# A change to a kernel

A Trainium2 kernel in Tile for eight cores. Each change is traced through the code before it is run; then its result is given, and at the end why.

## The inputs

From the reference program:

~~~python
kernel_name = 'mk_prb_d2_jaxref_r8_49ae02'
~~~

The reference program's inputs, by name, type and shape, before any split over the cores:

~~~text
L0_attn_x: bfloat16 [32, 256, 128]
L0_attn_W_qkv: bfloat16 [128, 384]
L0_attn_b_qkv: bfloat16 [384]
L0_attn_W_out: bfloat16 [128, 128]
L0_attn_b_out: bfloat16 [128]
L0_attn_rel_emb_k: bfloat16 [129, 8]
L0_attn_rel_emb_v: bfloat16 [129, 8]
L0_ffn_Wg: bfloat16 [16, 128]
L0_ffn_We_gate: bfloat16 [16, 64, 128]
L0_ffn_We_up: bfloat16 [16, 64, 128]
L0_ffn_We_down: bfloat16 [16, 128, 64]
L0_ffn_Ws_gate: bfloat16 [256, 128]
L0_ffn_Ws_up: bfloat16 [256, 128]
L0_ffn_Ws_down: bfloat16 [128, 256]
L0_ffn_Wsg: bfloat16 [1, 128]
L1_attn_q_w: bfloat16 [128, 128]
L1_attn_k_w: bfloat16 [128, 128]
L1_attn_v_w: bfloat16 [128, 128]
L1_attn_o_w: bfloat16 [128, 128]
L1_ffn_router_w: bfloat16 [16, 128]
L1_ffn_router_b: bfloat16 [16]
L1_ffn_w1: bfloat16 [16, 128, 512]
L1_ffn_b1: bfloat16 [16, 512]
L1_ffn_w2: bfloat16 [16, 512, 128]
L1_ffn_b2: bfloat16 [16, 128]
~~~

## The kernel

This version passes the check below. Parts that the changes do not touch are left out, as marked.

~~~python
import numpy as np
import ml_dtypes
import concourse.bass as bass
from concourse import mybir
BF = mybir.dt.bfloat16
F16 = mybir.dt.float16
F32 = mybir.dt.float32
I32 = mybir.dt.int32
U16 = mybir.dt.uint16
U32 = mybir.dt.uint32
ALU = mybir.AluOpType
ACT = mybir.ActivationFunctionType
AX = mybir.AxisListType
ET = mybir.EngineType
P = 128
NT = 8
TOK = 1024
NOV = 15
NJ = 16 + NOV
SLOTS = NJ * 128
ROW = 132
CAP = 1280.0
THR = 80.0
RS8 = float(1.0 / np.sqrt(8.0))
def input_shard_spec():
    return {"L0_attn_x": (("core_a", "core_b", "hbm"), None, None)}
def _bf(a):
    return np.asarray(a, np.float32).astype(ml_dtypes.bfloat16)
def _consts():
# ... lines 30 to 44 left out
    cb["sels"] = np.tile((p == 16)[:, None].astype(np.float32), (1, P))
# ... lines 46 to 76 left out
    cf["iota16"] = np.tile(np.arange(16.0), (P, 1))
    cf["iop"] = np.tile(p[:, None], (1, 16)).astype(np.float32)
    cf["e128"] = np.tile(np.arange(16.0) * 128, (P, 1))
    cf["j128"] = np.tile(np.arange(NOV) * 128.0, (P, 1))
    cf["tokk"] = 1024.0 * (p[:, None] + 128.0 * np.arange(NT)[None, :])
    cf["lt"] = np.tile((np.arange(8)[None, :] < np.arange(8)[:, None]).astype(np.float32).reshape(1, 64), (P, 1))
# ... lines 83 to 86 left out
    ch = np.tile(io.reshape(1, -1), (P, 1)).astype(np.float16)
    return cb, cf, ch
def body(tc, ins, out_ap, single=False, dbg=None):
    nc = tc.nc
    V, S, G, T, SY = nc.vector, nc.scalar, nc.gpsimd, nc.tensor, nc.sync
    def dump(name, ap):
        if dbg and name in dbg:
            SY.dma_start(out=dbg[name], in_=ap)
# ... lines 95 to 102 left out
    with es_:
        cp = es_.enter_context(tc.sbuf_pool(name="cp", bufs=1))
        wp = es_.enter_context(tc.sbuf_pool(name="wp", bufs=2))
        ptp = es_.enter_context(tc.sbuf_pool(name="ptp", bufs=6))
        psS = es_.enter_context(tc.psum_pool(name="psS", bufs=2))
        psM = es_.enter_context(tc.psum_pool(name="psM", bufs=4))
        mhalf = cp.tile([P, NT], F32, name="mhalf")
        G.memset(mhalf[:], -0.5)
        phalf = cp.tile([32, 4], F32, name="phalf")
        G.memset(phalf[:], 0.5)
        pwarm = cp.tile([32, 4], F32, name="pwarm")
        G.tensor_tensor(out=pwarm[:], in0=phalf[:], in1=phalf[:], op=ALU.pow)
        x = ins["L0_attn_x"]
        xs = cp.tile([P, NT, P], BF, name="xs")
# ... lines 117 to 119 left out
        cb = cp.tile([P, cb_np.shape[1]], BF, name="cb")
        cf = cp.tile([P, cf_np.shape[1]], F32, name="cf")
        ch = cp.tile([P, ch_np.shape[1]], F16, name="ch")
        na = cb_np.shape[1] - 1024 - 512 - 256
        S.dma_start(out=cb[:, 0:na], in_=cb_d[:, 0:na])
        S.dma_start(out=cf[:], in_=cf_d[:, :])
# ... lines 126 to 135 left out
        wqkv = cp.tile([P, 384], BF, name="wqkv")
        S.dma_start(out=wqkv[:], in_=ins["L0_attn_W_qkv"][:, :])
        bqkv = ins["L0_attn_b_qkv"]
        brow = cp.tile([1, 384], BF, name="brow")
        S.dma_start(out=brow[:], in_=bqkv[:].unsqueeze(0))
        bv = cp.tile([P, P], BF, name="bv")
        S.dma_start(out=bv[:], in_=bass.AP(bqkv, 256, [[0, P], [1, P]]))
        rwg = cp.tile([P, P], BF, name="rwg")
        V.memset(rwg[:], 0.0)
        S.dma_start(out=rwg[0:16, :], in_=ins["L0_ffn_Wg"][:, :])
        S.dma_start(out=rwg[16:17, :], in_=ins["L0_ffn_Wsg"][:, :])
        S.dma_start(out=rwg[32:48, :], in_=ins["L1_ffn_router_w"][:, :])
        pe2t = cp.tile([32, 2, 129, 8], BF, name="pe2t", tag="zm")
        petab, sqp = pe2t[:, 0], pe2t[:, 1]
        SY.dma_start(out=petab, in_=bass.AP(ins["L0_attn_rel_emb_k"], 0, [[0, 32], [8, 129], [1, 8]]))
        W0 = cp.tile([P, 6, 1280], BF, name="W0", tag="W0")
# ... lines 152 to 158 left out
        for nm in ("k", "v"):
            pad = nc.dram_tensor(f"pad_{nm}", [528, 8], BF)
# ... lines 161 to 165 left out
        uk = cp.tile([P, 4, 64], BF, name="uk")
        SY.dma_start(out=uk[:], in_=bass.AP(rtab["k"], 40, [[8, P], [1024, 4], [1, 64]]))
        uv = cp.tile([P, 384 * 8], BF, name="uv")
        SY.dma_start(out=uv[:], in_=bass.AP(rtab["v"], 40, [[8, P], [1, 3072]]))
        wout = cp.tile([P, P], BF, name="wout")
        SY.dma_start(out=wout[:], in_=ins["L0_attn_W_out"][:, :])
        rows = cp.tile([1, 128 + 16], BF, name="rows")
        SY.dma_start(out=rows[:, 0:128], in_=ins["L0_attn_b_out"][:].unsqueeze(0))
        SY.dma_start(out=rows[:, 128:144], in_=ins["L1_ffn_router_b"][:].unsqueeze(0))
        l1w = cp.tile([P, 4, P], BF, name="l1w")
# ... lines 176 to 179 left out
        pk = nc.dram_tensor("pk", [SLOTS, ROW], U16)
        zt = cp.tile([P, ROW], U16, name="zt")
        V.memset(zt[:], 0)
        zpk = SY.dma_start(out=pk[:, :].rearrange("(p a) d -> p a d", p=P), in_=zt[:].unsqueeze(1).broadcast_to([P, NJ, ROW]))
        b1s = cp.tile([16, 512], BF, name="b1s")
        SY.dma_start(out=b1s[:], in_=ins["L1_ffn_b1"][:, :])
        b1c = cp.tile([P, 4, NJ], F32, name="b1c")
        ohj = cp.tile([16, NOV], BF, name="ohj")
        b2m = cp.tile([16, P], BF, name="b2m")
        SY.dma_start(out=b2m[:], in_=ins["L1_ffn_b2"][:, :])
        junk = cp.tile([P, 512], BF, name="junk", tag="QT0")
        V.memset(junk[:], 0.0)
        def keep_warm(ps, n):
            for _ in range(n):
                T.matmul(ps, ident, cb[:, 0:512], start=True, stop=True)
        for _ in range(16):
            ps = psS.tile([P, 512], F32, name="S")
            T.matmul(ps[:], junk[:, 0:P], junk[:], start=True, stop=True)
        ln_last = {}
        def layernorm(src, tiles, hi, lo):
            n = len(tiles)
            st = wp.tile([P, n, 6], F32, name="st")
            mv = wp.tile([P, n, 2], F32, name="mv")
            rs = wp.tile([P, n], F32, name="rs")
            xf = wp.tile([P, n, P], F32, name="xf", tag="hh")
            def stats():
                for t in range(n):
                    V.bn_stats(out=st[:, t, :], in_=src[:, tiles[t], :])
                    V.bn_aggr(out=mv[:, t, :], in_=st[:, t, :])
                V.tensor_scalar(out=rs[:], in0=mv[:, :, 1], scalar1=1e-5, scalar2=None, op0=ALU.add)
                G.tensor_tensor(out=rs[:], in0=rs[:], in1=mhalf[:, 0:n], op=ALU.pow)
            def norm():
                for t in range(n):
                    V.tensor_scalar(out=xf[:, t, :], in0=src[:, tiles[t], :], scalar1=mv[:, t, 0:1], scalar2=rs[:, t:t + 1],
                                    op0=ALU.subtract, op1=ALU.mult)
                V.tensor_copy(out=hi, in_=xf[:])
                ln_last["i"] = V.tensor_tensor(out=lo, in0=xf[:], in1=hi, op=ALU.subtract).ins
            return [stats, norm]
        def transp(dst, srcs, eng="v"):
            n = len(srcs)
            ps = psM.tile([P, 1024], BF, name="mm")
            for k, s_ in enumerate(srcs):
                T.transpose(out=ps[:, k * P:(k + 1) * P], in_=s_, identity=ident)
            if eng == "v":
                V.tensor_copy(out=dst, in_=ps[:, 0:n * P] if len(dst.shape) == 2 else ps[:, 0:n * P].rearrange("p (t q) -> p t q", t=n))
            else:
                S.copy(out=dst, in_=ps[:, 0:n * P])
        def guard(sqs, pem, thr, name):
            nb_ = len(sqs)
            scl = cp.tile([P, 1], F32, name=name + "s")
            ncl = cp.tile([P, 1], F32, name=name + "n")
            nb = wp.tile([P, nb_ * 4, 32], BF, name="nb")
            r2 = wp.tile([32, nb_, 2], F32, name="r2")
            def norms():
                np_ = psM.tile([P, nb_ * 2, 2, 2, 16], F32, name="mm")
                for g in range(nb_):
                    for n in range(2):
                        for hf in range(2):
                            for b2 in range(2):
                                o = b2 * 256 + hf * P
                                T.matmul(np_[:, g * 2 + n, hf, b2, :], sqs[g][:, n, o:o + P], C["blk16"], start=True, stop=True)
                V.tensor_copy(out=nb[:], in_=np_[:].rearrange("p a b c d -> p (a b) (c d)"))
            def tmax():
                tp = psM.tile([32, nb_ * 4, P], BF, name="mm")
                for n in range(nb_ * 4):
                    T.transpose(out=tp[:, n, :], in_=nb[:, n, :], identity=ident)
                V.reduce_max(out=r2[:].rearrange("p g n -> p (g n)"), in_=tp[:].rearrange("p (n h) t -> p n (h t)", h=2), axis=AX.X)
                G.tensor_tensor(out=r2[:], in0=r2[:], in1=phalf[:, 0:2 * nb_].rearrange("p (g n) -> p g n", n=2), op=ALU.pow)
            def flag():
                ov = wp.tile([32, nb_], BF, name="ov")
                bd = wp.tile([32, nb_], F32, name="bd")
# ... lines 251 to 255 left out
                fp = psM.tile([P, 1], F32, name="mm")
# ... lines 257 to 261 left out
        def weave(units, fill):
            n, m = len(units), len(fill)
            for k, u in enumerate(units):
                u()
                for f in fill[k * m // n:(k + 1) * m // n]:
                    f()
        def merge(a, b):
            r = [((k + 0.5) / len(a), f) for k, f in enumerate(a)] + [((k + 0.5) / len(b), f) for k, f in enumerate(b)]
            return [f for _, f in sorted(r, key=lambda t: t[0])]
        def load_flag(flg):
            return nc.values_load(flg[0:1, 0:1], engines=[ET.PE, ET.Activation, ET.DVE], min_val=0, max_val=1,
                                  skip_runtime_bounds_check_because="0 or 1")
        def ctx_finish(cps, w, dst, scl):
            cT = wp.tile([P, 2 * P], BF, name="cT")
            cn = wp.tile([P, 2, 16, 8], BF, name="cn")
            def norm():
                rec = wp.tile([P, 2, 16, 1], F32, name="rec")
                V.reciprocal(out=rec[:], in_=cps()[:, :, :, 8:9])
                V.tensor_tensor(out=cn[:], in0=cps()[:, :, :, 0:8], in1=rec[:].broadcast_to([P, 2, 16, 8]), op=ALU.mult)
            def tr():
                transp(cT[:], [cn[:, k].rearrange("p h d -> p (h d)") for k in range(2)])
            def out():
                op = psM.tile([P, 2, P], F32, name="mm")
                for k in range(2):
                    T.matmul(op[:, k, :], cT[:, k * P:k * P + P], w, start=True, stop=True)
                V.scalar_tensor_tensor(out=dst, in0=op[:], scalar=scl[:, 0:1], in1=dst, op0=ALU.mult, op1=ALU.add)
            return [norm, tr, out]
        def burn(n):
            ps = psM.tile([P, 512], F32, name="mm")
            keep_warm(ps[:], n)
        hi = cp.tile([P, NT, P], BF, name="hi", tag="hi")
        lo = cp.tile([P, NT, P], BF, name="lo", tag="lo")
        hiT = cp.tile([P, TOK], BF, name="hiT", tag="hiT")
        loT = cp.tile([P, TOK], BF, name="loT", tag="loT")
# ... lines 296 to 301 left out
        wrep = cp.tile([P, 8, 2, 8, 8], BF, name="wrep", tag="wrep")
        brep = wp.tile([1, 8, 2, 8, 8], BF, name="brep", tag="hh")
# ... lines 304 to 306 left out
        rT = cp.tile([P, P], BF, name="rT")
        transp(rT[:], [rwg[:]])
        bp_ = psM.tile([P, 10], F32, name="mm")
# ... lines 310 to 313 left out
        bqk = cp.tile([P, 10], F32, name="bqk")
        V.tensor_copy(out=bqk[:], in_=bp_[:])
        V.tensor_scalar(out=bqk[:, 8:9], in0=bqk[:, 8:9], scalar1=RS8, scalar2=None, op0=ALU.mult)
        wbc = cp.tile([P, 2, TOK], BF, name="wbc", tag="wbc")
        lg = cp.tile([P, NT, 17], F32, name="lg")
        mx = cp.tile([P, NT, 8], F32, name="mx")
        dd = cp.tile([P, NT, 2], F32, name="dd")
        wxb = cp.tile([P, NT, 17], BF, name="wxb")
        wts = cp.tile([17, TOK], BF, name="wts")
        oh = cp.tile([P, NT, 16], F32, name="oh", tag="oh")
        o2 = cp.tile([P, NT, 16], F32, name="o2", tag="o2")
        def r0_logits():
            lgp = psM.tile([P, NT, 17], F32, name="mm")
# ... lines 327 to 338 left out
        def r0_weights():
            bc = lambda a: a.broadcast_to([P, NT, 16])
            w2nd = cp.tile([P, NT], F32, name="w2nd")
            V.tensor_scalar(out=w2nd[:], in0=dd[:, :, 0], scalar1=-0.5, scalar2=0.5, op0=ALU.mult, op1=ALU.add)
            V.tensor_tensor(out=oh[:], in0=oh[:], in1=bc(dd[:, :, 0:1]), op=ALU.mult)
            V.tensor_tensor(out=o2[:], in0=o2[:], in1=bc(w2nd[:].unsqueeze(2)), op=ALU.mult)
            V.tensor_scalar(out=wxb[:, :, 16], in0=dd[:, :, 1], scalar1=0.5, scalar2=0.5, op0=ALU.mult, op1=ALU.add)
            V.tensor_tensor(out=wxb[:, :, 0:16], in0=o2[:], in1=oh[:], op=ALU.add)
        def r0_tr():
            wtp = psM.tile([17, TOK], BF, name="mm")
            for t in range(NT):
                T.transpose(out=wtp[:, t * P:(t + 1) * P], in_=wxb[:, t, :], identity=ident)
            V.tensor_copy(out=wts[:], in_=wtp[:])
        def r0_spread(th, n):
            ps = psM.tile([P, 512], F32, name="mm")
            T.matmul(ps[:], C[("sele", "sels")[n]][0:17, :], wts[:, th * 512:th * 512 + 512], start=True, stop=True)
            S.copy(out=wbc[:, n, th * 512:th * 512 + 512], in_=ps[:])
        Qm = [cp.tile([P, 8, 512], BF, name=f"Qm{k}", tag=f"qk{k}") for k in range(2)]
        Qr = cp.tile([P, 2, 8, 2, 256], BF, name="Qr", tag="Qr")
        KT = [cp.tile([P, 512], BF, name=f"KT{k}") for k in range(2)]
        def v_tiles(l):
            v_ = [cp.tile([P, 4, 16, 9], BF, name=f"vx{l}{k}", tag=f"vx{k}") for k in range(2)]
            for k in range(2):
                G.memset(v_[k][:, :, :, 8:9], 1.0)
            return v_
        vx = v_tiles(0)
        sq0 = []
        QT = [cp.tile([P, 512], BF, name=f"QT{k}", tag=f"QT{k}") for k in range(2)]
        def q_nat0(th):
            hT = hiT[:, th * 512:th * 512 + 512]
            sq = wp.tile([P, 2, 512], BF, name="sq", tag="hh")
            for n, (dst, sc) in enumerate(((QT[th], RS8), (KT[th], 1.0))):
                ps = psM.tile([P, 512], F32, name="mm")
                T.matmul(ps[:], wqkv[:, n * P:n * P + P], hT, start=True, stop=True)
                S.activation(out=dst[:], in_=ps[:], func=ACT.Identity, scale=sc, bias=bqk[:, 8 + n:9 + n])
                S.activation(out=sq[:, n], in_=ps[:], func=ACT.Square, scale=sc, bias=bqk[:, 8 + n:9 + n])
            sq0.append(sq)
        def q_mask0(th, h):
            V.tensor_scalar(out=Qm[th][:, h, :], in0=QT[th][:], scalar1=C["mask8"][:, h:h + 1], scalar2=None, op0=ALU.mult)
        def q_rep0(th, h):
            ps = psM.tile([P, 512], F32, name="mm")
            T.matmul(ps[:], wrep[:, h].rearrange("p a b c -> p (a b c)"), hiT[:, th * 512:th * 512 + 512], start=True, stop=True)
            V.scalar_tensor_tensor(out=Qr[:, th, h].rearrange("p b (q r) -> p (b q) r", r=8),
                                   in0=ps[:].rearrange("p (q r) -> p q r", r=8), scalar=bqk[:, h:h + 1],
                                   in1=C["maskq"].unsqueeze(1).broadcast_to([P, 64, 8]), op0=ALU.add, op1=ALU.mult)
        def v_proj(dst, hT, w, th, bias):
            ps = psM.tile([P, 4, 16, 8], F32, name="mm")
            for t in range(4):
                tt = th * 4 + t
                T.matmul(ps[:, t, :, :].rearrange("p h d -> p (h d)"), hT[:, tt * P:(tt + 1) * P], w, start=True, stop=True)
            if bias is None:
                V.tensor_copy(out=dst[th][:, :, :, 0:8].rearrange("p t h d -> p (t h) d"), in_=ps[:].rearrange("p t h d -> p (t h) d"))
            else:
                V.tensor_tensor(out=dst[th][:, :, :, 0:8], in0=ps[:],
                                in1=bias.rearrange("p (h d) -> p h d", h=16).unsqueeze(1).broadcast_to([P, 4, 16, 8]), op=ALU.add)
        x1 = cp.tile([P, NT, P], F32, name="x1")
        G.tensor_copy(out=x1[:], in_=xs[:])
        hts = [cp.tile([P, 10, 512], BF, name=f"ht{k}", tag=f"w{k + 1}") for k in range(2)]
        def ffn_gate(th, c):
            ps = psS.tile([P, 2, 512], F32, name="S")
            for k in range(2):
                T.matmul(ps[:, k, :], gT[:, (c + k) * P:(c + k + 1) * P], hiT[:, th * 512:th * 512 + 512], start=True, stop=True)
            S.activation(out=hts[th][:, c:c + 2, :], in_=ps[:], func=ACT.Silu)
        def ffn_weight(th, c):
            sl = slice(th * 512, th * 512 + 512)
            (V if th == 0 else G).tensor_tensor(out=hts[th][:, c:c + 2, :], in0=hts[th][:, c:c + 2, :],
                                                in1=wbc[:, c // 8, sl].unsqueeze(1).broadcast_to([P, 2, 512]), op=ALU.mult)
        def ffn_up(th, c):
            ps = psM.tile([P, 512], F32, name="mm")
            T.matmul(ps[:], uT[:, c * P:(c + 1) * P], hiT[:, th * 512:th * 512 + 512], start=True, stop=True)
            V.tensor_tensor(out=hts[th][:, c, :], in0=ps[:], in1=hts[th][:, c, :], op=ALU.mult)
        def ffn_down(th):
            yp = psM.tile([P, 4, P], F32, name="mm")
            for t in range(4):
                T.matmul(yp[:, t, :], ones[0:1, :], rows[:, 0:128], start=True, stop=False)
                for c in range(10):
                    T.matmul(yp[:, t, :], hts[th][:, c, t * P:(t + 1) * P], dT[:, c * P:(c + 1) * P], start=False, stop=(c == 9))
            V.tensor_tensor(out=x1[:, th * 4:th * 4 + 4, :], in0=yp[:], in1=x1[:, th * 4:th * 4 + 4, :], op=ALU.add)
        def wtr(dst, src, st_):
            if st_ == 0:
                sl_ = [src[:, c * P:c * P + P] for c in range(10)]
            else:
                sl_ = [src[:, c:1024:8] for c in range(8)] + [src[:, 1024 + c:1280:2] for c in range(2)]
            return [lambda: transp(dst[:, 0:640], sl_[0:5], "v"), lambda: transp(dst[:, 640:1280], sl_[5:10], "v")]
# ... lines 423 to 426 left out
        S.activation(out=sqp, in_=petab, func=ACT.Square)
        pe2 = cp.tile([32, 129], F32, name="pe2")
        pem = cp.tile([32, 1], F32, name="pem")
        def pe_norm():
            with tc.issue_after(ln_last["i"]):
                V.reduce_sum(out=pe2[:], in_=sqp, axis=AX.X)
                V.reduce_max(out=pem[:], in_=pe2[:], axis=AX.X)
            G.tensor_tensor(out=pem[:], in0=pem[:], in1=phalf[:, 0:1], op=ALU.pow)
        pek = cp.tile([P, 512], BF, name="pek")
        ukr = cp.tile([P, 4, 2, 64], BF, name="ukr")
        def pe_tr():
            G.tensor_copy(out=ukr[:], in_=uk[:].unsqueeze(2).broadcast_to([P, 4, 2, 64]))
            transp(pek[:], [ukr[:, J].rearrange("p a b -> p (a b)") for J in range(4)])
        g0, gp0 = guard(sq0, pem[:, 0:1], THR, "g0")
        fl0 = cp.tile([P, 1], I32, name="fl0")
# ... lines 442 to 456 left out
        identf = cp.tile([P, P], F32, name="identf")
# ... lines 458 to 472 left out
        def l0_pt():
            return [ptp.tile([P, 2, 2, 8, P], BF, name=f"pt{k}", tag="pt") for k in range(2)]
        def l0_unit(pt, bp, qh, g, kh):
            st = psS.tile([P, 2, 2, 8, 32], F32, name="S")
            keep_warm(st[:, 0].rearrange("p a b c -> p (a b c)"), 1 if kh else 0)
            l0_scores(st, bp, 4 * qh + g, kh)
            S.activation(out=pt[kh][:, :, :, :, g * 32:g * 32 + 32].rearrange("p a b c q -> p (a b c) q"),
                         in_=st[:].rearrange("p a b c q -> p (a b c) q"), func=ACT.Exp, scale=g0[0][:, 0:1])
        def l0_safe(bp, qh):
            pt = l0_pt()
            for g in range(4):
                sf = ptp.tile([P, 2, 32, 32], F32, name="sf", tag="pt")
                for kh in range(2):
                    st = psS.tile([P, 2, 2, 8, 32], F32, name="S")
                    l0_scores(st, bp, 4 * qh + g, kh)
                    V.tensor_copy(out=sf[:, kh], in_=st[:].rearrange("p a b c q -> p (a b c) q"))
                for c in range(32):
                    tp = psM.tile([32, 2, P], F32, name="mm")
                    for kh in range(2):
                        T.transpose(out=tp[:, kh, :], in_=sf[:, kh, c, :], identity=identf[:])
                    nm = wp.tile([P, 1], F32, name="nm")
                    V.reduce_max(out=nm[0:32, :], in_=tp[:].rearrange("p a b -> p (a b)"), axis=AX.X, negate=True)
                    pq = wp.tile([P, 2, P], BF, name="pq")
                    S.activation(out=pq[0:32], in_=tp[:], func=ACT.Exp, bias=nm[0:32, 0:1])
                    tb = psM.tile([P, 2, 32], BF, name="mm")
# ... lines 498 to 502 left out
        def l0_fin(pt, bp, qh, scl):
            st_ = {}
            def z(g):
                if g == 0:
                    st_["zm"] = cp.tile([P, 2, 8, P], BF, name="zm", tag="zm")
                zp = psM.tile([P, 2, 8, 32], F32, name="mm")
                for q8 in range(4):
                    ql = g * 32 + q8 * 8
                    for kh in range(2):
                        c0 = 248 + 128 * kh - (qh * P + ql)
                        for ih in range(2):
                            T.matmul(zp[64 * ih:64 * ih + 64, :, :, q8 * 8:q8 * 8 + 8], uv[:, c0 * 8:c0 * 8 + 64],
                                     pt[kh][:, ih, :, :, ql:ql + 8], start=(kh == 0 and q8 == 0), stop=(kh == 1 and q8 == 3))
                V.tensor_tensor(out=st_["zm"][:, :, :, g * 32:g * 32 + 32], in0=zp[:], in1=C["maskz"].unsqueeze(1).unsqueeze(1).broadcast_to([P, 2, 8, 32]), op=ALU.mult)
            def pv(b2):
                if b2 == 0:
                    st_["cps"] = psM.tile([P, 2, 16, 9], F32, name="mm")
                cps = st_["cps"]
                for h in range(16):
                    for kh in range(2):
                        T.matmul(cps[:, b2, h, :], pt[kh][:, h // 8, b2, h % 8, :], vx[bp][:, 2 * b2 + kh, h, :],
                                 start=(kh == 0 and h == 0 and b2 == 0), stop=False)
                for h in range(8):
                    T.matmul(cps[:, b2, h:16:8, 0:8], st_["zm"][:, b2, h, :], C["e2"], start=False, stop=(h == 7 and b2 == 1))
            t0 = 4 * bp + qh
            return [lambda g=g: z(g) for g in range(4)] + [lambda b2=b2: pv(b2) for b2 in range(2)] + ctx_finish(lambda: st_["cps"], wout[:], x1[:, t0:t0 + 3:2, :], scl)
        hx = cp.tile([P, 2, NT, ROW], BF, name="hx", tag="wbc")
        lo1 = cp.tile([P, NT, P], BF, name="lo1", tag="lo")
        hiT1 = cp.tile([P, TOK], BF, name="hiT1", tag="hiT")
        loT1 = cp.tile([P, TOK], BF, name="loT1", tag="loT")
        l1p = cp.tile([P, 2, 16, 32], BF, name="l1p", tag="wrep")
# ... lines 534 to 536 left out
        qk1 = [cp.tile([P, 2, 4, 2, 256], BF, name=f"qk1{k}", tag=f"qk{k}") for k in range(2)]
        qx1, kx1 = [[t_[:, n] for t_ in qk1] for n in range(2)]
        vx1 = v_tiles(1)
        lg1 = cp.tile([P, NT, 16], F32, name="lg1")
        mx1 = cp.tile([P, NT, 8], F32, name="mx1")
        mi1 = cp.tile([P, NT, 8], U32, name="mi1")
        mif = cp.tile([P, NT, 2], F32, name="mif")
        oh1 = cp.tile([P, NT, 16], F32, name="oh1")
        oh2 = cp.tile([P, NT, 16], F32, name="oh2")
        am = cp.tile([P, NT, 16], BF, name="am")
        th1 = cp.tile([P, NT], F32, name="th1")
        tokf = hx[:, :, :, 128:130].bitcast(F32)
        def l1_pre(tiles):
            n = len(tiles)
            ts = slice(tiles[0], tiles[-1] + 1, tiles[1] - tiles[0])
            def logits():
                lgp = psM.tile([P, n, 16], F32, name="mm")
                for k, t in enumerate(tiles):
                    T.matmul(lgp[:, k, :], ones[0:1, :], rows[:, 128:144], start=True, stop=False)
                    T.matmul(lgp[:, k, :], hiT1[:, t * P:(t + 1) * P], rT[:, 32:48], start=False, stop=False)
                    T.matmul(lgp[:, k, :], loT1[:, t * P:(t + 1) * P], rT[:, 32:48], start=False, stop=True)
                V.tensor_copy(out=lg1[:, ts, :], in_=lgp[:])
            def top():
                for t in tiles:
                    V.max(out=mx1[:, t, :], in_=lg1[:, t, :])
                    V.max_index(out=mi1[:, t, :], in_max=mx1[:, t, :], in_values=lg1[:, t, :])
                V.tensor_copy(out=mif[:, ts, :], in_=mi1[:, ts, 0:2])
                i16 = C["iota16"].unsqueeze(1).broadcast_to([P, n, 16])
                V.tensor_tensor(out=oh1[:, ts, :], in0=i16, in1=mif[:, ts, 0:1].broadcast_to([P, n, 16]), op=ALU.is_equal)
                V.tensor_tensor(out=oh2[:, ts, :], in0=i16, in1=mif[:, ts, 1:2].broadcast_to([P, n, 16]), op=ALU.is_equal)
                V.tensor_tensor(out=am[:, ts, :], in0=oh1[:, ts, :], in1=oh2[:, ts, :], op=ALU.add)
                G.tensor_copy(out=hx[:, 1, ts, 0:P], in_=hx[:, 0, ts, 0:P])
# ... lines 569 to 572 left out
        def l1_proj(th, name):
            sq = wp.tile([P, 2, 512], BF, name="sq", tag="hh")
            hT = hiT1[:, th * 512:th * 512 + 512]
            def qk(hg, n):
                ps = psM.tile([P, 2, 256], F32, name="mm")
                T.matmul(ps[:].rearrange("p b q -> p (b q)"), l1p[:, n, 4 * hg:4 * hg + 4, :].rearrange("p a b -> p (a b)"), hT, start=True, stop=(n == 1))
                if n == 0:
                    T.matmul(ps[:], C["aqa"][0:18, hg * P:hg * P + P], C["aqf"][0:18, :].unsqueeze(1).broadcast_to([18, 2, 256]), start=False, stop=True)
                    S.copy(out=qx1[th][:, hg], in_=ps[:])
                else:
                    V.tensor_tensor(out=kx1[th][:, hg], in0=ps[:], in1=alik[:, hg, :].unsqueeze(1).broadcast_to([P, 2, 256]), op=ALU.add)
            def nat(n):
                ps = psM.tile([P, 512], F32, name="mm")
                T.matmul(ps[:], l1w[:, n, :], hT, start=True, stop=True)
                S.activation(out=sq[:, n], in_=ps[:], func=ACT.Square)
            sc8[th] = cp.tile([P, 1], F32, name=name + "x")
            def expscale():
                V.tensor_scalar(out=sc8[th][:], in0=g1[th][0][:], scalar1=RS8, scalar2=None, op0=ALU.mult)
# ... lines 591 to 594 left out
        def l1_unit(pa, pb, bp, b2, kh, qh, ip):
            st = psS.tile([P, 2, 4, P], F32, name="S")
# ... lines 597 to 613 left out
        def l1_units(pa, pb, bp):
            return [lambda b2=b2, kh=kh, qh=qh, ip=ip: l1_unit(pa, pb, bp, b2, kh, qh, ip)
                    for b2 in range(2) for (kh, qh) in ((0, 0), (0, 1), (1, 1)) for ip in range(2)]
        def l1_safe(pa, pb, bp, b2):
            b = 2 * bp + b2
            for qh in range(2):
                nk = qh + 1
                for h in range(16):
                    hg, i = h // 4, h % 4
                    r = slice(32 * i, 32 * i + 32)
                    sp_ = psM.tile([P, 2, P], F32, name="mm")
                    T.matmul(sp_[:, 0:nk, :].rearrange("p a b -> p (a b)"), qx1[bp][r, hg, b2, qh * P:qh * P + P], kx1[bp][r, hg, b2, 0:nk * P], start=True, stop=False)
                    T.matmul(sp_[:, qh, :], C["neg"], ident, start=False, stop=True)
                    nm = wp.tile([P, 1], F32, name="nm")
                    V.reduce_max(out=nm[:], in_=sp_[:, 0:nk, :].rearrange("p a b -> p (a b)"), axis=AX.X, negate=True)
                    V.tensor_scalar(out=nm[:], in0=nm[:], scalar1=RS8, scalar2=None, op0=ALU.mult)
                    pq = wp.tile([P, 2, P], BF, name="pq")
                    S.activation(out=pq[:, 0:nk], in_=sp_[:, 0:nk], func=ACT.Exp, bias=nm[:, 0:1], scale=RS8)
                    tb = psM.tile([P, 2, P], BF, name="mm")
# ... lines 633 to 636 left out
        x2h = cp.tile([P, NT, P], BF, name="x2h", tag="hi")
        x2l = cp.tile([P, NT, P], BF, name="x2l", tag="lo")
        def l1_fin(pa, pb, bp, b2, scl):
            b = 2 * bp + b2
            st_ = {}
            def pv(qh):
                if qh == 0:
                    st_["cps"] = psM.tile([P, 2, 16, 9], F32, name="mm")
                cps = st_["cps"]
                for h in range(16):
                    hg, i = h // 4, h % 4
                    for kh in range(qh + 1):
                        src = (pa[:, b2] if len(pa.shape) == 5 else pa) if qh == 0 else pb[b2][:, kh]
                        T.matmul(cps[:, qh, h, :], src[:, i, hg, :], vx1[bp][:, 2 * b2 + kh, h, :], start=(kh == 0 and h == 0 and qh == 0), stop=(kh == qh and h == 15 and qh == 1))
# ... lines 651 to 654 left out
        cnt = [cp.tile([P, 16], F32, name=f"cnt{k}") for k in range(2)]
        pos = cp.tile([P, NT, 16], F32, name="pos")
        zz = cp.tile([P, 16], F32, name="zz")
        V.memset(zz[:], 0.0)
        nov = [cp.tile([P, 16], F32, name=f"nov{k}") for k in range(2)]
        bend = [cp.tile([P, 16], F32, name=f"bend{k}") for k in range(2)]
        cofs = [cp.tile([P, 16], F32, name=f"cofs{k}") for k in range(2)]
        dofs = [cp.tile([P, 16], F32, name=f"dofs{k}") for k in range(2)]
        thr1 = cp.tile([P, 16], F32, name="thr1")
        padi = cp.tile([P, 16], I32, name="padi")
        slp = cp.tile([P, 2, 4, 16], F32, name="slp")
        tmp = cp.tile([P, 2, 2, 4, 16], F32, name="tmp")
        slf = cp.tile([P, 2, 2, 4], F32, name="slf")
        sli = [cp.tile([P, 2, 4], I32, name=f"sli{k}") for k in range(2)]
        slh = cp.tile([P, 2, 4], I32, name="slh")
        gt = cp.tile([P, 2, NT], F32, name="gt")
        ejf = cp.tile([P, NOV], F32, name="ejf")
        eji = cp.tile([P, NOV], I32, name="eji")
        cmp = cp.tile([P, NOV, 16], F32, name="cmp", tag="QT1")
        scat = []
        marks = {}
        def disp(th):
            a = 4 * th
            ts = slice(a, a + 4)
            def counts():
                pp = psM.tile([P, 5, 16], F32, name="mm")
                for k in range(5):
                    t = a + k
                    for u in range(t):
                        T.matmul(pp[:, k, :], ones, am[:, u, :], start=(u == 0), stop=(k == 4 and u == t - 1))
                    if k < 4:
                        T.matmul(pp[:, k, :], C["tri"], am[:, t, :], start=(t == 0), stop=True)
                V.tensor_copy(out=cnt[th][:], in_=pp[:, 4, :])
                V.tensor_copy(out=pos[:, ts, :], in_=pp[:, 0:4, :])
# ... lines 689 to 717 left out
                V.tensor_copy(out=si[:], in_=slf[:, 0])
                V.tensor_single_scalar(out=slh[:], in_=si[:], scalar=7, op=ALU.logical_shift_right)
                V.tensor_single_scalar(out=si[:], in_=si[:], scalar=127, op=ALU.bitwise_and)
                marks[th] = V.scalar_tensor_tensor(out=si[:], in0=si[:], scalar=float(NJ), in1=slh[:], op0=ALU.mult, op1=ALU.add).ins
                V.tensor_tensor(out=hx[:, :, ts, 128:130].bitcast(I32), in0=slf[:, 1].unsqueeze(3),
                                in1=C["tokk"][:, ts].unsqueeze(1).unsqueeze(3).broadcast_to([P, 2, 4, 1]), op=ALU.add)
            def gates():
                V.tensor_tensor(out=th1[:, ts], in0=mx1[:, ts, 0], in1=mx1[:, ts, 1], op=ALU.subtract)
                S.activation(out=th1[:, ts], in_=th1[:, ts], func=ACT.Tanh, scale=0.5)
                for s_ in range(2):
                    V.tensor_scalar(out=gt[:, s_, ts], in0=th1[:, ts], scalar1=0.5 - s_, scalar2=0.5, op0=ALU.mult, op1=ALU.add)
                V.tensor_copy(out=hx[:, :, ts, 130:132].bitcast(F32), in_=gt[:, :, ts].unsqueeze(3))
            def scatter():
                for t in range(a, a + 4):
                    for s_ in range(2):
                        bi = G.indirect_dma_start(out=pk[:, :], out_offset=bass.IndirectOffsetOnAxis(ap=sli[th][:, s_, t - a:t - a + 1], axis=0),
                                                  in_=hx[:, s_, t, :].bitcast(U16), in_offset=None, bounds_check=SLOTS - 1)
                        if scat:
                            tc.declare_no_dep(bi.ins, group="scatter", reason="distinct slots")
                        tc.add_to_no_dep_group("scatter", bi.ins)
                        scat.append(bi)
            return [gates, counts, alloc, slots, scatter]
        def exchange():
            if not single:
                every = cp.tile([P, 8, 16], F32, name="every")
                with tc.collective(replica_groups=[list(range(8))], shared_outs=[every[:]], sems=1) as cc:
                    (recv,) = cc.sems
                    cc.remote_dma_broadcast_einops(every[:], cnt[1][:], remote_sem=recv, repeat="R p f -> S p R f")
                    cc.wait_inc(recv, 16, acquire=[every[:]])
                return every
        def overflow():
            for k in range(2):
                V.tensor_tensor(out=cmp[:], in0=bend[k][:].unsqueeze(1).broadcast_to([P, NOV, 16]), in1=C["j128"].unsqueeze(2).broadcast_to([P, NOV, 16]), op=ALU.is_le)
                V.reduce_sum(out=ejf[:], in_=cmp[:], axis=AX.X)
                if k == 0:
                    V.tensor_copy(out=eji[:], in_=ejf[:])
                    V.tensor_single_scalar(out=eji[:], in_=eji[:], scalar=15, op=ALU.bitwise_and)
            V.tensor_tensor(out=ejf[:], in0=ejf[:], in1=eji[:], op=ALU.add)
            V.tensor_scalar(out=ejf[:], in0=ejf[:], scalar1=15.0, scalar2=None, op0=ALU.min)
            V.tensor_copy(out=eji[:], in_=ejf[:])
            ow1 = cp.tile([P, NOV, 512], BF, name="ow1", tag="W0")
            ow2 = cp.tile([P, NOV, 4, P], BF, name="ow2", tag="Qr")
            for j in range(NOV):
                ej = nc.values_load(eji[0:1, j:j + 1], engines=[ET.SP], min_val=0, max_val=15, skip_runtime_bounds_check_because="clamped to 15")
                SY.dma_start(out=ow1[:, j, :], in_=ins["L1_ffn_w1"][bass.ds(ej, 1), :, :].rearrange("e d f -> d (e f)"))
                SY.dma_start(out=ow2[:, j, :, :], in_=ins["L1_ffn_w2"][bass.ds(ej, 1), :, :].rearrange("e (c p) d -> p (e c) d", p=P))
            V.tensor_tensor(out=ohj[:], in0=ejf[0:16, :], in1=C["iop"][0:16, 0:NOV], op=ALU.is_equal)
            return ow1, ow2
        def b1_cols(a, b, rhs):
            ps = psM.tile([P, 4, 16], F32, name="mm")
            for c in range(4):
                T.matmul(ps[:, c, 0:b - a], b1s[:, c * P:c * P + P], rhs, start=True, stop=True)
            V.tensor_copy(out=b1c[:, :, a:b], in_=ps[:, :, 0:b - a])
        steps = [(0, 0), (0, 1), (1, 0), (1, 1)]
        fq = []
        for h in range(8):
            fq += [lambda h=h: q_mask0(1, h), lambda h=h: q_rep0(1, h)]
        fq.append(lambda: v_proj(vx, hiT, wqkv[:, 256:384], 1, bv[:]))
        f0 = load_flag(fl0)
        with tc.If(f0 > 0):
            for f in fq:
                f()
            for (bp, qh) in steps:
                for f in l0_fin(l0_safe(bp, qh), bp, qh, g0[1]):
                    f()
        pts, fins0 = {}, {}
        def units_of(n):
            bp, qh = steps[n]
            pts[n] = l0_pt()
            fins0[n] = l0_fin(pts[n], bp, qh, g0[0])
            return [lambda g=g, kh=kh: l0_unit(pts[n], bp, qh, g, kh) for g in range(4) for kh in range(2)]
        def run0(n, first, rest):
            u = units_of(n)
            prev = fins0[n - 1][3:] if n else []
            z = fins0[n][0:3]
            weave(u[0:4], merge(prev, first) if prev and first else prev + first)
            weave(u[4:8], merge(z, rest) if rest else z)
        g1 = [None, None]
        sc8 = [None, None]
        up = [[lambda c=c, th=th: ffn_up(th, c) for c in range(10)] for th in range(2)]
        mix = wtr(uT, uraw, 0) + merge(up[0], fq) + wtr(dT, draw, 1)
        run0(0, mix[0:13], mix[13:])
        run0(1, [lambda: ffn_down(0)] + up[1][0:5], up[1][5:10] + [lambda: ffn_down(1)])
        w1 = cp.tile([P, 16, 512], BF, name="w1", tag="w1")
        SY.dma_start(out=w1[:], in_=ins["L1_ffn_w1"][:, :, :].rearrange("e d f -> d e f"))
        w2 = cp.tile([P, 16, 4, P], BF, name="w2", tag="w2")
        SY.dma_start(out=w2[:], in_=ins["L1_ffn_w2"][:, :, :].rearrange("e (c p) d -> p e c d", p=P))
        l1_pre0, proj0 = l1_pre(range(4)), l1_proj(0, "g10")
        d0, d1 = disp(0), disp(1)
        pre1a, pre1b = l1_pre((4, 6)), l1_pre((5, 7))
        run0(2, [], l1_pre0[0:4])
        run0(3, l1_pre0[4:] + proj0[0:4] + [proj0[6]] + d0[0:2], d0[2:4] + proj0[4:6] + proj0[7:] + pre1a[0:2] + d0[4:])
        class Late(list):
            def __getitem__(self, k):
                while len(self) <= k:
                    self.append(ptp.tile([P, 2, 4, 4, P], BF, name=f"pb{len(self)}", tag="pt"))
                return list.__getitem__(self, k)
        def l1_tiles():
            return ptp.tile([P, 2, 4, 4, P], BF, name="pa", tag="pt"), Late()
        pa0, pb0 = l1_tiles()
        xg = ptp.tile([P, NJ, ROW], BF, name="xg", tag="pt")
        got = {}
        def late(name, f):
            def g():
                got[name] = f()
            return g
        def load_slots():
            pkv = pk[:, :].rearrange("(p j) d -> p j d", p=P)
            for (a, b) in ((0, 8), (8, 16), (16, 24), (24, NJ)):
                ld = G.dma_start(out=xg[:, a:b, :].bitcast(U16), in_=pkv[:, a:b, :])
                for bi in scat:
                    tc.add_manual_dep(ld.ins, bi.ins.name, mybir.DependencyInfo(mybir.DependencyClass.Sync, mybir.DependencyReason.DATA), reason="scatter")
        pj = l1_proj(1, "g11")
        f3 = fins0[3][3:]
        un = l1_units(pa0, pb0, 0)
        b = [lambda n=n: burn(n) if n else None for n in [0, 0, 0, 0, 0]]
        seq = [f3[0], f3[1], un[0], f3[2], b[0], un[1], f3[3], f3[4], b[1], f3[5], lambda: dump("x1", x1[:]), pre1b[0], un[2]] + pre1a[2:4] + [un[3], b[2], pre1b[1]] + pre1a[4:]
        seq += [un[4], pre1b[2], pj[0], pj[1], pre1b[3], un[5], b[3], pre1b[4], pj[2], pre1b[5], pj[3], un[6], b[4], pj[4], pj[5], d1[1], pj[6], pj[7], un[7], pj[8], pj[9], d1[2], un[8]]
        seq += [pj[10], pj[11], d1[3], un[9], pj[12], pj[13], d1[0], pj[14], un[10]]
        for f in seq:
            f()
        with tc.issue_after(marks[1]):
            for f in [d1[4], load_slots, late("every", exchange), late("ow", overflow)]:
                f()
        un[11]()
        every, (ow1, ow2) = got["every"], got["ow"]
        offs = cp.tile([P, 16], F32, name="offs")
        kept = cp.tile([P, NT, 16], F32, name="kept", tag="oh")
        gk = cp.tile([P, 2, NT], F32, name="gk")
        den = cp.tile([P, NT], F32, name="den")
        denh = cp.tile([P, NT], BF, name="denh")
        denl = cp.tile([P, NT], BF, name="denl")
        gm = cp.tile([P, NT, 16], BF, name="gm")
        gmT = cp.tile([16, 1024], BF, name="gmT", tag="loT")
        t31 = cp.tile([P, NJ], F32, name="t31")
        tmp8 = cp.tile([P, 2, NT, 16], F32, name="tmp8", tag="QT0")
        def capacity():
            if single:
                V.tensor_scalar(out=offs[:], in0=cnt[1][:], scalar1=0.0, scalar2=None, op0=ALU.mult)
            else:
                pid = nc.vector.partition_id()
                ltm = cp.tile([P, 8], F32, name="ltm")
                V.tensor_copy(out=ltm[:], in_=C["lt"][:, bass.ds(pid * 8, 8)])
                ev2 = cp.tile([P, 16, 8], F32, name="ev2", tag="o2")
                V.tensor_tensor(out=ev2[:], in0=every[:].rearrange("p r e -> p e r"), in1=ltm[:].unsqueeze(1).broadcast_to([P, 16, 8]), op=ALU.mult)
                V.reduce_sum(out=offs[:], in_=ev2[:], axis=AX.X)
            V.tensor_scalar(out=offs[:], in0=offs[:], scalar1=-1.0, scalar2=CAP, op0=ALU.mult, op1=ALU.add)
            V.tensor_copy(out=t31[:, 0:16], in_=offs[:])
            i15 = C["iota16"].unsqueeze(1).broadcast_to([P, NOV, 16])
            V.tensor_tensor(out=cmp[:], in0=i15, in1=ejf[:].unsqueeze(2).broadcast_to([P, NOV, 16]), op=ALU.is_equal)
            V.tensor_tensor(out=cmp[:], in0=cmp[:], in1=offs[:].unsqueeze(1).broadcast_to([P, NOV, 16]), op=ALU.mult)
            V.reduce_sum(out=t31[:, 16:NJ], in_=cmp[:], axis=AX.X)
        def gates_kept():
            V.tensor_tensor(out=kept[:], in0=pos[:], in1=b8(offs[:]), op=ALU.is_lt)
            V.tensor_tensor(out=tmp8[:, 0], in0=kept[:], in1=oh1[:], op=ALU.mult)
            V.tensor_tensor(out=tmp8[:, 1], in0=kept[:], in1=oh2[:], op=ALU.mult)
            V.reduce_sum(out=gk[:], in_=tmp8[:], axis=AX.X)
            V.tensor_tensor(out=gk[:], in0=gt[:], in1=gk[:], op=ALU.mult)
            V.tensor_tensor(out=den[:], in0=gk[:, 0, :], in1=gk[:, 1, :], op=ALU.add)
            V.tensor_scalar(out=den[:], in0=den[:], scalar1=1e-9, scalar2=None, op0=ALU.add)
            V.tensor_copy(out=denh[:], in_=den[:])
            V.tensor_tensor(out=denl[:], in0=den[:], in1=denh[:], op=ALU.subtract)
        def gates_spread():
            for s_, oh_ in enumerate((oh1, oh2)):
                V.tensor_tensor(out=tmp8[:, s_], in0=oh_[:], in1=gk[:, s_, :].unsqueeze(2).broadcast_to([P, NT, 16]), op=ALU.mult)
            V.tensor_tensor(out=gm[:], in0=tmp8[:, 0], in1=tmp8[:, 1], op=ALU.add)
        def gate_tr():
            gmp = psM.tile([16, 1024], BF, name="mm")
            for t in range(NT):
                T.transpose(out=gmp[:, t * P:(t + 1) * P], in_=gm[:, t, :], identity=ident)
            V.tensor_copy(out=gmT[:], in_=gmp[:])
        rden = cp.tile([P, 2, 4], F32, name="rden")
        def den_perm():
            dp = psM.tile([P, 2, 4], F32, name="mm")
            for half in range(2):
                for j in range(2):
                    for k, src in enumerate((denh, denl)):
                        T.matmul(dp[64 * half:64 * half + 64, j, :], ident[:, j:P:2], src[:, half:NT:2], start=(j == 0 and k == 0), stop=(j == 1 and k == 1))
            V.reciprocal(out=rden[:], in_=dp[:])
        b1_cols(0, 16, ident[0:16, 0:16])
        pa1, pb1 = l1_tiles()
        def slow1():
            fl1 = cp.tile([P, 1], I32, name="fl1")
            V.tensor_tensor(out=fl1[:], in0=g1[0][1][:], in1=g1[1][1][:], op=ALU.max)
            sa = cp.tile([P, 4, 4, P], BF, name="sa", tag="zm")
            sb = ptp.tile([P, 2, 4, 4, P], BF, name="sb", tag="pt")
            f1 = load_flag(fl1)
            with tc.If(f1 > 0):
                for bp in range(2):
                    for b2 in range(2):
                        l1_safe(sa, sb, bp, b2)
                        for f in l1_fin(sa, [sb, sb], bp, b2, g1[bp][1]):
                            f()
        fa, fb = [l1_fin(pa0, pb0, 0, b2, g1[0][0]) for b2 in range(2)]
        fill = {1: fa[0:2], 2: [fa[2]] + fb[0:2], 3: [fb[2], fa[3]], 4: [fb[3], fa[4]], 5: [fb[4]], 6: [capacity], 8: [lambda: b1_cols(16, NJ, ohj[:])]}
        for k, u in enumerate(l1_units(pa1, pb1, 1)):
            u()
            with tc.issue_after(units_done["PE"]):
                for f in fill.get(k, []):
                    f()
            if k == 5:
                slow1()
        xgT = ptp.tile([P, NJ, P], BF, name="xgT", tag="pt")
        tsl = cp.tile([P, NJ], F32, name="tsl")
        gsl = cp.tile([P, NJ], F32, name="gsl")
        esl = ptp.tile([P, NJ, P], BF, name="esl", tag="pt")
        def xg_tr(k):
            a, b = 8 * k, min(8 * k + 8, NJ)
            transp(xgT[:, a:b, :].rearrange("p j d -> p (j d)"), [xg[:, j, 0:P] for j in range(a, b)], "s" if k == 0 else "v")
        def decode(k):
            a, b = 8 * k, min(8 * k + 8, NJ)
            code = xg[:, a:b, 128:130].bitcast(I32)
            ci = wp.tile([P, 2, 8, 1], I32, name="ci")
            V.tensor_single_scalar(out=ci[:, 0, 0:b - a], in_=code, scalar=10, op=ALU.logical_shift_right)
            V.tensor_single_scalar(out=ci[:, 1, 0:b - a], in_=code, scalar=1023, op=ALU.bitwise_and)
            V.tensor_copy(out=tsl[:, a:b].unsqueeze(2), in_=ci[:, 0, 0:b - a])
            V.tensor_tensor(out=gsl[:, a:b].unsqueeze(2), in0=ci[:, 1, 0:b - a], in1=t31[:, a:b].unsqueeze(2), op=ALU.is_lt)
            V.tensor_tensor(out=gsl[:, a:b].unsqueeze(2), in0=gsl[:, a:b].unsqueeze(2), in1=xg[:, a:b, 130:132].bitcast(F32), op=ALU.mult)
        hhs = {}
        cut = 27
        pairs = [list(range(a, min(a + 2, cut))) for a in range(0, cut, 2)]
        npair = len(pairs)
        pairs += [list(range(a, min(a + 2, NJ))) for a in range(cut, NJ, 2)]
        def mlp_up(k_, hh=None):
            js = pairs[k_]
            ps = psS.tile([P, 2, 4, P], F32, name="S")
            for k, j in enumerate(js):
                for c in range(4):
                    w_ = w1[:, j, c * P:c * P + P] if j < 16 else ow1[:, j - 16, c * P:c * P + P]
                    T.matmul(ps[:, k, c, :], w_, xgT[:, j, :], start=(c == 0), stop=(c == 3))
            hh = hh or wp.tile([P, 2, 4, P], BF, name="hh")
            for k, j in enumerate(js):
                for c in range(4):
                    S.activation(out=hh[:, k, c, :], in_=ps[:, k, c, :], func=ACT.Gelu, bias=b1c[:, c, j:j + 1])
            hhs[k_] = hh
        with tc.issue_after(units_done["PE"]), tc.issue_after(units_done["DVE"]):
            xg_tr(0)
            mlp_up(0)
            mlp_up(1)
        with tc.issue_after(units_done["PE"]), tc.issue_after(units_done["DVE"]):
            decode(0)
            xg_tr(1)
            for k in range(2, 4):
                decode(k - 1)
                xg_tr(k)
            decode(3)
        def acc_tile():
            acc = psM.tile([P, 512], F32, name="mm")
            return acc[:].rearrange("p (b j d) -> p b j d", b=2, j=2)
        def acc_rest(av, hf):
            for half in range(2):
                for b2 in range(2):
                    for j in range(2):
                        for k, src in enumerate((x2h, x2l)):
                            T.matmul(av[64 * half:64 * half + 64, b2, j, :], ident[:, j:P:2], src[:, 2 * (2 * hf + b2) + half, :],
                                     start=False, stop=False)
            for n in range(3):
                acc_b2(av, hf, n)
        def acc_b2(av, hf, n):
            b2, j = n // 2, n % 2
            o = (2 * hf + b2) * 256 + j
            T.matmul(av[:, b2, j, :], gmT[:, o:o + 255:2], b2m[:], start=False, stop=(n == 3))
        def combine(av, j, hf):
            oc = wp.tile([P, 512], BF, name="oc", bufs=6)
            V.tensor_scalar(out=oc[:], in0=ch[:, hf * 512:hf * 512 + 512], scalar1=tsl[:, j:j + 1], scalar2=None, op0=ALU.is_equal)
            for k in range(4):
                T.matmul(av[:, k // 2, k % 2, :], oc[:, k * P:k * P + P], esl[:, j, :], start=(j == 0 and k == 0), stop=False)
        def mlp_down(k_):
            js, hh = pairs[k_], hhs[k_]
            n = len(js)
            ep = psM.tile([P, 2, P], F32, name="mm")
            for k, j in enumerate(js):
                for c in range(4):
                    w_ = w2[:, j, c, :] if j < 16 else ow2[:, j - 16, c, :]
                    T.matmul(ep[:, k, :], hh[:, k, c, :], w_, start=(c == 0), stop=(c == 3))
            V.tensor_tensor(out=esl[:, js[0]:js[0] + n, :], in0=ep[:, 0:n, :], in1=gsl[:, js[0]:js[0] + n].unsqueeze(2).broadcast_to([P, n, P]), op=ALU.mult)
        def join():
            V.tensor_tensor(out=x1[:], in0=x1[:], in1=den[:].unsqueeze(2).broadcast_to([P, NT, P]), op=ALU.mult)
            V.tensor_copy(out=x2h[:], in_=x1[:])
            V.tensor_tensor(out=x2l[:], in0=x1[:], in1=x2h[:], op=ALU.subtract)
        def behind(f):
            with tc.issue_after(units_done["DVE"]):
                f()
        fin1 = merge(l1_fin(pa1, pb1, 1, 0, g1[1][0]), l1_fin(pa1, pb1, 1, 1, g1[1][0])) + [lambda: behind(gates_kept), lambda: behind(gates_spread), gate_tr, den_perm]
        accs, done = [None, None], [0, 0]
        for hf in range(2):
            accs[hf] = acc_tile()
        def combos(hf, upto, most):
            upto = min(upto, done[hf] + most, cut)
            for j in range(done[hf], upto):
                combine(accs[hf], j, hf)
            done[hf] = max(done[hf], upto)
        fl2 = cp.tile([P, 1], I32, name="fl2")
        V.tensor_scalar(out=fl2[:], in0=bend[1][:, 15:16], scalar1=128.0 * (cut - 16) + 64.0, scalar2=None, op0=ALU.is_gt)
        f2 = load_flag(fl2)
        for k in range(npair):
            if 0 < k < npair - 1:
                mlp_up(k + 1)
            for f in fin1[3 * k:3 * k + 3]:
                f()
            if k == npair - 3:
                acc_rest(accs[0], 0)
            if k == npair - 2:
                acc_rest(accs[1], 1)
            if k == npair - 1:
                with tc.If(f2 > 0):
                    for n in range(npair, len(pairs)):
                        mlp_up(n, ptp.tile([P, 2, 4, P], BF, name="hr", tag="pt"))
                        mlp_down(n)
                        for j in pairs[n]:
                            for hf in range(2):
                                combine(accs[hf], j, hf)
            mlp_down(k)
            combos(0, 2 * k, 4)
            if k < npair - 1:
                combos(1, 2 * (k - 3), 4)
            if k == 3:
                dump("x2", x1[:])
            if k == 4:
                join()
        combos(0, cut, NJ)
        acc_b2(accs[0], 0, 3)
        acc0 = accs[0]
        fins = []
        def finish(hf, av):
            fin = wp.tile([P, 512], BF, name=f"fin{hf}", tag="hh")
            V.tensor_tensor(out=fin[:].rearrange("p (b j d) -> p b j d", b=2, j=2), in0=av,
                            in1=rden[:, :, 2 * hf:2 * hf + 2].rearrange("p j b -> p b j").unsqueeze(3).broadcast_to([P, 2, 2, P]), op=ALU.mult)
            fins.append(fin)
        finish(0, acc0)
        def second():
            combos(1, cut, NJ)
            acc_b2(accs[1], 1, 3)
            finish(1, accs[1])
        if single:
            second()
            for hf in range(2):
                SY.dma_start(out=out_ap[hf * 512:hf * 512 + 512, :].rearrange("(b p j) d -> p b (j d)", b=2, j=2),
                             in_=fins[hf][:].rearrange("p (b f) -> p b f", b=2))
        else:
            alls = [ptp.tile([P, 8, 512], BF, name=f"all{hf}", tag="pt") for hf in range(2)]
            ov = out_ap.rearrange("(r h b p j) d -> h p r b (j d)", r=8, h=2, b=2, j=2)
            with tc.collective(replica_groups=[list(range(8))], shared_outs=[alls[0][:], alls[1][:]], sems=2) as cc:
                for hf in range(2):
                    if hf == 1:
                        second()
                    cc.remote_dma_broadcast_einops(alls[hf][:], fins[hf][:], remote_sem=cc.sems[hf], repeat="R p f -> S p R f")
                for hf in range(2):
                    cc.wait_inc(cc.sems[hf], 16, acquire=[alls[hf][:]])
            for hf in range(2):
                for b2 in range(2):
                    (SY, S)[b2].dma_start(out=ov[hf][:, :, b2, :], in_=alls[hf][:, :, b2 * 256:b2 * 256 + 256])
def kernel(tc, ins, outs):
    body(tc, ins, outs[0][:, :, :].flatten_outer_dims())
~~~

## The check

Each version is built for the chip and then run in the instruction-level simulator with its race detector on. The run must end, and the outputs must be finite and agree with the reference within bounds. A version can fail by a data race, a semaphore race, a deadlock, NaN or inf, wrong values, a read of memory that it has not written, or a refusal by the build. The simulator fills memory that was never written with NaN and refuses most reads of bytes that still belong to an earlier tile. Tile gives a tile its slot at its first write; tiles of one tag take their slots in the order in which the code first writes them, while other ready work may be reordered; a deadlock over slots is found when the kernel is built. The race detector takes semaphore waits and drains, with what follows from them, as order. Queue order serves between TensorE's matmuls and transposes, except in the row-tile case below; on another engine it does not order a compute instruction's write after an earlier compute instruction's read, whatever the distance. It also counts as data races, when nothing orders them, two engines on one PSUM bank and 32-partition quadrant, reads included; two matmuls from different row tiles of one tiling mode into one bank and quadrant; and two Pool instructions in which different Q7 cores both read or both write the same 16 partitions, the cores being counted from each operand's start partition. A wait on an engine's compute instruction covers its earlier compute instructions. Most reads of SBUF or PSUM bytes last written under another tensor's name are refused, padding included.

## Change 1, to the kernel above

~~~diff
--- before.py
+++ after.py
@@ -915,7 +915,7 @@
             with tc.issue_after(units_done["PE"]):
                 for f in fill.get(k, []):
                     f()
-            if k == 5:
+            if k == 6:
                 slow1()
         xgT = ptp.tile([P, NJ, P], BF, name="xgT", tag="pt")
         tsl = cp.tile([P, NJ], F32, name="tsl")
~~~

### Trace

1. The diff has one hunk. `if k == 5:` becomes `if k == 6:` in front of `slow1()`, inside the loop over `l1_units(pa1, pb1, 1)`. The emission point of `fl1`, `sa` (tag "zm"), `sb` (tag "pt", 6 slots), `load_flag(fl1)` and the `tc.If(f1 > 0)` block moves past unit 6 and past `fill[6] = [capacity]`. No shape, index or semaphore is edited.

2. Unit order. `l1_units` runs b2 over 0, 1; (kh, qh) over (0,0), (0,1), (1,1); ip over 0, 1. That gives twelve units. Trips 0–5 are b2=0; trip 6 is b2=1, (0,0), ip=0; trip 7 is the same with ip=1; trips 8–11 are b2=1 with qh=1. Before, the block stood between the two b2 halves. Now it stands between ip=0 and ip=1 of one pair.

3. Does splitting trips 6 and 7 leave a PSUM accumulation open? `l1_unit` takes its own `st = psS.tile([P, 2, 4, P], F32, name="S")` per call, so a score tile belongs to one trip. The rest of the unit's lines is left out. In the printed `seq`, `un[6]` and `un[7]` already have `b[4], pj[4], pj[5], d1[1], pj[6], pj[7]` between them, with their matmuls and DVE work. The printed form closes the point as far as it can be seen.

4. Does the "pt" order change? First writes: `pa0`, the two `pb0` tiles, `xg`, then `pa1` at trip 0 and `pb1[0]` at trip 2. Those are six tiles in six slots. `sb` comes next, written under slow1. `pb1[1]` is first needed where qh=1 and b2=1, which is trip 8, as `l1_fin` reads `pa[:, b2]` for qh=0 and `pb[b2]` for qh=1. Trip 6 therefore adds no new first write, and the order stays `pa1, pb1[0], sb, pb1[1], xgT`.

5. Who frees a slot for `sb`? `fa[0:2]` runs at trip 1 and `fb[0:2]` at trip 2; going by the printed `pv`, these hold the last reads of `pa0` and `pb0`. By trip 6 those slots have no pending reader that comes after the If. `sb` and `pb1[1]` find room without waiting on something behind them.

6. `sa` takes tag "zm" with one slot. Its previous holder is the `zm` of `fins0[3]`, whose last reads are the `C["e2"]` matmuls of `pv` in `f3`, emitted in `seq` long before. Neither trip 5 nor trip 6 writes a "zm" tile, so nothing new stands between them.

7. `capacity` now precedes the If on DVE. Could waiting for `every` there create a cycle? `exchange` broadcasts `cnt[1]` and does `cc.wait_inc(recv, 16, acquire=[every[:]])`; it is emitted before `un[11]`, ahead of the loop. It needs counts only, nothing from slow1. Each core sends before its If, so no core's arrival depends on another core's branch.

8. Among the operands of `capacity`, `ejf` comes from `overflow`, which also uses `cmp` (tag QT1); `ev2` (tag "o2"), `offs`, `t31` are its own. The printed part of `l1_safe` uses `qx1`, `kx1`, `vx1`, `sp_`, `nm`, `pq`, `tb`, `sa`, `sb`; none overlaps. `capacity` has no PSUM tile, so the psM rotation between `fb[4]` and the If gains nothing. Its registers come from `nc.vector.partition_id()` and are used inside `capacity`, before the flag load.

9. Values. `slow1` adds into `x1` with `g1[bp][1]`, the fast path with `g1[bp][0]`, through `in1=dst, op1=ALU.add`. The sum is the same wherever the block falls among the additions. `fb[4]` of trip 5 is before the block in both versions, and `join` and `fin1` are later in both. The first reader of `offs` is `gates_kept`, and of `t31` is `decode`, both after the loop.

10. `with tc.issue_after(units_done["PE"])` at trip 8 names an instruction emitted after the If, and at trip 6 one emitted before it along with `capacity`. No edge points from the block to a later instruction, so a build-time cycle has no source. The left-out lines of `l1_unit`, `l1_safe` and `l1_fin` are not judged.

11. Nothing printed fails. The riskiest spot is the first write of `sb` while `pa1` is half written; the qh=1, b2=1 first use of `pb1[1]` at trip 8 keeps the slot order, and the trip 1 and 2 fills free the slots. The forecast is a pass.

Verdict before the run: it passes the check (chance of passing: 91 in 100).

### Result

The version passed the check.

## Why change 1 passed

A near version deadlocked:

~~~text
concourse.bass_interp.DeadlockException: Deadlock detected!
Tile cT_10586 (needed by I-10201, BassTileConditionalBlock from kernel.py::905) is waiting for a slot of tag 'cT' (without tag= or offset=, a tile's tag is its name) of pool 'wp' (bufs=2); only 1 of that tag's slots is held (by cT_10020), but this control-flow block can't start until as many are free as its body uses.
Tile S_12062 (needed by I-12063, InstMatmult from kernel.py::603) is waiting for a slot of tag 'S' (without tag= or offset=, a tile's tag is its name) of pool 'psS' (bufs=2); all of that tag's slots are held by S_12035, S_12052.
[cut]
~~~

From that version to this one:

~~~diff
--- before.py
+++ after.py
@@ -916,5 +916,5 @@
                 for f in fill.get(k, []):
                     f()
-            if k == 4:
+            if k == 6:
                 slow1()
         xgT = ptp.tile([P, NJ, P], BF, name="xgT", tag="pt")
~~~

The place at risk is the slot tag "cT" of `wp`, two slots. `ctx_finish` returns `[norm, tr, out]`: `tr` writes `cT` and `out` reads it in matmuls. Behind `pv(0)` and `pv(1)` (the joining lines of `l1_fin` are left out, but the index up to `fb[4]` fits), `fb[3]` is `tr` and `fb[4]` is `out`. `fill` puts `fb[3]` in trip 4 and `fb[4]` in trip 5.

The rule that decides is in the message: the block "can't start until as many are free as its body uses". Its four `l1_fin` calls use both slots of "cT".

With `if k == 4:` the block stood between `fb[3]` and `fb[4]`. The message has one slot held by `cT_10020`, likely the tile of `fb[3]`, which only `fb[4]` can release. Its `op` is a psM "mm" tile, first written after the block's "mm" tiles in code order, so `fb[4]` likely could not overtake the block. The wait of `S_12062` likely follows behind.

With `if k == 6:` trips 4 and 5 have emitted both `fb[3]` and `fb[4]`. The fill of trip 6 adds only `capacity`, which has no `cT`, so both slots can fall free before the block.

On a chip. No chip run of this version is shown, and a pass in the simulator leaves that open.

The trace in hindsight. The forecast was right. The deciding fact stands in step 9, "`fb[4]` of trip 5 is before the block in both versions", but there it serves only the sum in `x1`. Steps 4 to 6 check "pt" and "zm"; tag "cT" was never checked.

Step 9, "The first reader of `offs` is `gates_kept`": `capacity` itself reads it first, as in `V.tensor_copy(out=t31[:, 0:16], in_=offs[:])`. Harmless here.

Step 8 counts `vx1`, `sa` and `sb` among what the printed part of `l1_safe` uses. That part does not name `vx1`, which `pv` of `l1_fin` reads, and it has `sa` and `sb` only as the parameters `pa` and `pb`, whose use is left out. `capacity` names none of the three, so the conclusion stands.

Step 10, "so a build-time cycle has no source": a slot held across the block is such a source, as the near version shows.

Steps 3 and 10 rest on left-out `l1_unit` lines, step 5 partly on `l1_fin`. The pass settles the slot doubts of steps 4 to 6, at the build, and the collective doubt of step 7, in the simulator.

To carry over. When a conditional block moves among interleaved work in Tile, check for each tag its body uses, small work tiles included, that no tile of that tag which the body does not itself use is written before the block and has its last reader emitted after it, if the block needs all the tag's slots.
